# Graph network: sum aggregation with batch-normed MLP, then three graph convolutions

A Trainium2 kernel in raw Bass, and a series of changes to it. Each change is traced through the code, then its result is given.

The kernel runs four aggregation passes over groups of edges and a dense stage for each, one instruction stream per engine. The gpsimd engine gathers source rows into `ring`, the vector engine builds one-hot matrices and adds the tensor engine's per-group sums into `acc`, and the scalar engine moves results out of PSUM and evaluates activations. Node rows are handled in chunks of CHUNK columns that alternate between the two halves of buffers such as `xs`, `us` and `ts` and between the two banks of a PSUM pair. In the first pass the hidden activations are stored to `h_d` while batch statistics are collected, and are loaded back into `hs` afterwards to be normalised. All order between engines and DMAs comes from counting semaphores, such as `s_hs`, `s_hst`, `d["v"]`, `d["tt"]` and `d["self"]`, whose targets are computed from the chunk or group number.

## The inputs

The reference program's inputs, by name, type and shape:

~~~text
x: float32 [6250, 256]
src: int32 [106250]
dst: int32 [106250]
L0_gnn_W1: float32 [256, 1024]
L0_gnn_b1: float32 [1024]
L0_gnn_gamma: float32 [1024]
L0_gnn_beta: float32 [1024]
L0_gnn_W2: float32 [1024, 256]
L0_gnn_b2: float32 [256]
L1_gnn_W1: float32 [256, 256]
L1_gnn_b1: float32 [256]
L1_gnn_W2: float32 [256, 256]
L1_gnn_b2: float32 [256]
L1_gnn_W3: float32 [256, 256]
L1_gnn_b3: float32 [256]
~~~

## The kernel

This version passes the check below.

~~~python
from contextlib import ExitStack
import concourse.bass as bass
from concourse import mybir
F32 = mybir.dt.float32
I32 = mybir.dt.int32
U32 = mybir.dt.uint32
ALU = mybir.AluOpType
ACT = mybir.ActivationFunctionType
AX_X = mybir.AxisListType.X
P = 128
TILES = 8
SLOTS = 4
LAG = 2
WIN = 128
CHUNK = 256
PAD_DST = 8192
EPS = 1e-5
def gnn_kernel(nc, x, src, dst, w1, b1, gamma, beta, w2, b2, wl, bl, out):
    N, D = x.shape
    E = src.shape[0]
    HID = w1.shape[1]
    DH, HT = D // P, HID // P
    GE = TILES * P
    NG = -(-E // GE)
    TAIL = E - (NG - 1) * GE
    NWIN = -(-N // WIN)
    NCOL = max(N, NWIN * WIN) + WIN
    NB = -(-N // P)
    NCH = N // CHUNK
    REM = N - NCH * CHUNK
    BPC = CHUNK // P
    NP = NG // (2 * SLOTS)
    REST = 2 * (NP - LAG)
    assert NG % (2 * SLOTS) == 0 and NG <= P and NCH % 2 == 0 and 0 < REM <= P and D == 2 * P and HT % 2 == 0
    assert NCH - REST == 2
    assert N < PAD_DST - WIN
    x1_d = nc.dram_tensor("x1_d", (N, D), F32).ap()
    tables = [nc.dram_tensor(f"table{i}_d", (N, D), F32).ap() for i in range(2)]
    h_d = nc.dram_tensor("h_d", ((NCH + 1) * P, HT * CHUNK), F32).ap()
    with ExitStack() as ctx:
        def sb(name, shape, dt=F32):
            return ctx.enter_context(nc.sbuf_tensor(name, shape, dt))
        def sem(name):
            return ctx.enter_context(nc.semaphore(name))
        banks = [ctx.enter_context(nc.psum_tensor(f"bank{i}", [P, 512], F32)) for i in range(8)]
        iota = sb("iota", [P, P])
        iota1 = sb("iota1", [P, P])
        iotap = sb("iotap", [P, 1])
        ident = sb("ident", [P, P])
        before = sb("before", [NG, NG])
        ones = sb("ones", [P, 1])
        eps = sb("eps", [P, 1])
        w1_s = sb("w1_s", [P, DH, HID])
        w2_s = sb("w2_s", [P, HT, D])
        wraw = sb("wraw", [P, 3, DH, D])
        wt_s = sb("wt_s", [P, 3, DH, D])
        bnrow = sb("bnrow", [3 * HT, P])
        bncol = sb("bncol", [P, 3 * HT])
        bias_bc = sb("bias_bc", [P, 4, D])
        idx = sb("idx", [P, NG, TILES], I32)
        rel = sb("rel", [P, NG + 1, TILES])
        dst1 = sb("dst1", [P, NG, TILES])
        ctl = sb("ctl", [1, NG, 4], I32)
        early = sb("early", [1, 1], I32)
        least = sb("least", [1, NG])
        late = sb("late", [1, 3, NG])
        acc = sb("acc", [P, DH, NCOL])
        degrow = sb("degrow", [1, NCOL])
        ring = sb("ring", [P, SLOTS, TILES, D])
        idxbuf = sb("idxbuf", [P, SLOTS, TILES], I32)
        hot = sb("hot", [P, 2, TILES, WIN])
        hotx = sb("hotx", [P, TILES, WIN])
        relx = sb("relx", [P, 2, TILES])
        deg = sb("deg", [NB, P])
        degsum = sb("degsum", [P, NB])
        degroot = sb("degroot", [P, NB])
        dinv = sb("dinv", [P, NB])
        stats = sb("stats", [P, HT, NCH + 1, 6])
        bnmv = sb("bnmv", [P, HT, 2])
        bntmp = sb("bntmp", [P, 3, HT])
        bnscale = sb("bnscale", [P, HT])
        bnbias = sb("bnbias", [P, HT])
        xs = sb("xs", [P, 2, BPC, D])
        x1s = sb("x1s", [P, 2, BPC, D])
        ts = sb("ts", [P, 2, BPC, D])
        hs = sb("hs", [P, 2, HT, CHUNK])
        us = sb("us", [P, 2, DH, CHUNK])
        yt = sb("yt", [P, BPC, D])
        lnst = sb("lnst", [P, BPC, 6])
        lnmv = sb("lnmv", [P, BPC, 2])
        lnstd = sb("lnstd", [P, BPC])
        lnrec = sb("lnrec", [P, BPC])
        flat = ring[:, :, :, :].rearrange("p s t d -> p (s t d)")
        def stage(i):
            return flat[0:NG, i * GE:(i + 1) * GE]
        dst_i, src_i = stage(0).bitcast(I32), stage(1).bitcast(I32)
        dst_f, src_f, rel_f, dst1_f = stage(2), stage(3), stage(4), stage(5)
        mask_f = stage(6)
        gcol = sb("gcol", [NG, 6])
        hT = flat[:, 0:2 * HT * CHUNK].rearrange("p (b m n) -> p b m n", b=2, m=HT)
        s_const = sem("s_const")
        s_edge = sem("s_edge")
        s_wts = sem("s_wts")
        s_setup = sem("s_setup")
        s_edgef = sem("s_edgef")
        s_ptr = sem("s_ptr")
        s_idx = sem("s_idx")
        s_wtp = sem("s_wtp")
        s_wtc = sem("s_wtc")
        s_xl = [sem(f"s_xl{i}") for i in range(2)]
        s_xt = sem("s_xt")
        s_own = sem("s_own")
        s_h = sem("s_h")
        s_stats = sem("s_stats")
        s_hs = sem("s_hs")
        s_hst = [sem(f"s_hst{i}") for i in range(2)]
        s_hl = [sem(f"s_hl{i}") for i in range(2)]
        s_degl = sem("s_degl")
        s_degt = sem("s_degt")
        s_deg = sem("s_deg")
        s_rt = sem("s_rt")
        s_apart = sem("s_apart")
        aggs = [{
            "idxbuf": sem(f"s_idxbuf{a}"),
            "rows": [sem(f"s_rows{a}_{q}") for q in range(SLOTS)],
            "hot": sem(f"s_hot{a}"),
            "sum": sem(f"s_sum{a}"),
            "acc": sem(f"s_acc{a}"),
            "hotx": sem(f"s_hotx{a}"), "sumx": sem(f"s_sumx{a}"), "accx": sem(f"s_accx{a}"),
        } for a in range(4)]
        dense = [{
            "chunk": sem(f"s_chunk{a}"),
            "relu": sem(f"s_relu{a}"),
            "y": sem(f"s_y{a}"),
            "v": sem(f"s_v{a}"),
            "std": sem(f"s_std{a}"),
            "xl": [sem(f"s_dxl{a}_{i}") for i in range(2)],
            "st": [sem(f"s_st{a}_{i}") for i in range(2)],
            "tt": sem(f"s_tt{a}"),
            "self": sem(f"s_self{a}"),
        } for a in range(4)]
        STEPS = [7, 2, 2, 6]
        ADDED, NORMED = 2, 4
        HP = HT // 2
        SUM0, ACC0 = SLOTS, 2
        block = ctx.enter_context(nc.Block())
        def wait(eng, s, n):
            if not isinstance(n, int) or n > 0:
                eng.wait_ge(s, n)
        def wait_apart(eng, s, n):
            wait(eng, s, n)
            if not isinstance(n, int):
                eng.sem_inc(s_apart)
        def order(eng, s):
            n = [0]
            def step(ins):
                n[0] += 1
                ins.then_inc(s, 1)
                eng.wait_ge(s, n[0])
            return step
        def if_early(eng, want):
            flag = eng.value_load(early[0:1, 0:1], min_val=0, max_val=1)
            return eng.If(flag > 0) if want else eng.If(flag < 1)
        def passes(eng, group, retire, rest, ahead=False):
            both = 2 * SLOTS
            behind = SLOTS if ahead else 0
            def some(i, gs):
                for g in gs:
                    group(i * both + g, g % SLOTS, i * 2 + g // SLOTS)
            if ahead:
                some(0, range(both))
            with eng.Fori(1 if ahead else 0, LAG + 1) as i:
                some(i, range(both))
            with if_early(eng, True):
                for u in range(2):
                    retire(u, u, 0, both * (LAG + 1) - behind)
            with eng.Fori(LAG + 1, NP) as i:
                for u in range(2):
                    some(i, range(u * SLOTS, (u + 1) * SLOTS))
                    with if_early(eng, True):
                        retire(i * 2 + (u - 2 * LAG), u, i - LAG, i * both + ((u + 1) * SLOTS - behind))
            with if_early(eng, False):
                for u in range(2):
                    retire(u, u, 0, NG)
                with eng.Fori(1, REST // 2) as i:
                    for u in range(2):
                        retire(i * 2 + u, u, i, NG)
            rest()
        LAST = [(NCH - 2, 0, CHUNK, NCH // 2 - 1), (NCH - 1, 1, CHUNK, NCH // 2 - 1), (NCH, 0, REM, NCH // 2)]
        def chunks(eng, body):
            for u in range(2):
                body(u, u, CHUNK, 0)
            with eng.Fori(1, NCH // 2) as i:
                for u in range(2):
                    body(i * 2 + u, u, CHUNK, i)
            body(NCH, 0, REM, NCH // 2)
        def cols(c, n):
            return bass.ds(c * CHUNK, n)
        def blocks(n):
            return [(b, min(P, n - b * P)) for b in range(-(-n // P))]
        def rows_of(t, c, n):
            v = t[bass.ds(c * CHUNK, n), :]
            return v.rearrange("(b p) d -> p b d", p=P) if n == CHUNK else v
        def tile_of(buf, u, n):
            return buf[:, u, :, :] if n == CHUNK else buf[0:n, u, 0, :]
        def halves(bank, n):
            return bank[:, :].rearrange("p (h n) -> p h n", h=DH)[:, :, 0:n]
        def stored(eng, a, per):
            eng.wait_ge(dense[a]["st"][0], 16 * per * (NCH // 2 + 1))
            eng.wait_ge(dense[a]["st"][1], 16 * per * (NCH // 2))
        @block.sync
        def _(sp):
            sp.wait_ge(s_const, 1)
            for t, e in ((dst_i, dst), (src_i, src)):
                sp.dma_start(t[0:NG - 1, :], e[0:(NG - 1) * GE].rearrange("(g e) -> g e", e=GE)).then_inc(s_edge, 16)
                sp.dma_start(t[NG - 1:NG, 0:TAIL], e[(NG - 1) * GE:E].rearrange("(a e) -> a e", a=1)).then_inc(s_edge, 16)
            sp.dma_start(w1_s[:, :, :], w1.rearrange("(h p) n -> p h n", p=P)).then_inc(s_wts, 16)
            sp.dma_start(w2_s[:, :, :], w2.rearrange("(m p) n -> p m n", p=P)).then_inc(s_wts, 16)
            for l in range(3):
                sp.dma_start(wraw[:, l, :, :], wl[l].rearrange("(h p) n -> p h n", p=P)).then_inc(s_wts, 16)
            for i, v in enumerate((b1, gamma, beta)):
                sp.dma_start(bnrow[i * HT:(i + 1) * HT, :], v.rearrange("(m p) -> m p", p=P)).then_inc(s_wts, 16)
            for i, v in enumerate((b2, *bl)):
                sp.dma_start(bias_bc[:, i, :], v.rearrange("(a n) -> a n", a=1).to_broadcast([P, D])).then_inc(s_wts, 16)
            def hidden_at(c):
                return h_d[bass.ds(c * P, P), :]
            def store_hidden(c, u):
                sp.wait_ge(s_hs, c * HP + HP)
                sp.dma_start(hidden_at(c), hs[:, u, :, :].rearrange("p m n -> p (m n)")).then_inc(s_hst[u], 16)
            def hidden_io(c, u, n, i):
                wait(sp, s_xt, c - 1)
                sp.dma_start(tile_of(xs, u, n), rows_of(x, c, n)).then_inc(s_xl[u], 16)
                if not isinstance(c, int) or c > 0:
                    store_hidden(c - 1, 1 - u)
            chunks(sp, hidden_io)
            store_hidden(NCH, 0)
            sp.wait_ge(aggs[0]["acc"], ACC0 + NG)
            sp.wait_ge(s_const, 2)
            full = (NB - 1) * P
            sp.dma_start(deg[0:NB - 1, :], degrow[0:1, 0:full]).then_inc(s_degl, 16)
            sp.dma_start(deg[NB - 1:NB, 0:N - full], degrow[0:1, full:N]).then_inc(s_degl, 16)
            def dense_io(a, source, stores):
                d, K = dense[a], STEPS[a]
                def load(c, u, n, i):
                    if a == 0:
                        wait(sp, d["relu"], c - 1)
                        sp.dma_start(hs[:, u, :, :].rearrange("p m n -> p (m n)"), hidden_at(c)).then_inc(s_hl[u], 16)
                    if source is not None:
                        wait(sp, d["v"], (c - 2) * K + ADDED)
                        sp.dma_start(tile_of(xs, u, n), rows_of(source, c, n)).then_inc(d["xl"][u], 16)
                def store(c, u, n):
                    sp.wait_ge(d["v"], c * K + K)
                    for buf, t in stores:
                        sp.dma_start(rows_of(t, c, n), tile_of(buf, u, n)).then_inc(d["st"][u], 16)
                def body(c, u, n, i):
                    load(c, u, n, i)
                    if not isinstance(c, int) or c > 0:
                        store(c - 1, 1 - u, CHUNK)
                chunks(sp, body)
                store(NCH, 0, REM)
            sp.wait_ge(s_hst[0], 16 * (NCH // 2 + 1))
            sp.wait_ge(s_hst[1], 16 * (NCH // 2))
            dense_io(0, x, ((x1s, x1_d), (ts, tables[0])))
            dense_io(1, None, ((ts, tables[1]),))
            dense_io(2, None, ((ts, tables[0]),))
            dense_io(3, x1_d, ((x1s, out),))
            stored(sp, 3, 1)
        @block.gpsimd
        def _(pool):
            first = TAIL // P * P
            pool.memset(src_i[:, first:GE], 0)
            pool.memset(dst_i[:, first:GE], PAD_DST).then_inc(s_const, 1)
            pool.memset(degrow[:, :], 0.0)
            pool.memset(deg[:, :], 0.0)
            for t, base, step, cm in ((iota, 0, 1, 0), (iota1, 1, 1, 0), (iotap, 0, 0, 1)):
                pool.iota(t[:, :], pattern=[[step, t.shape[1]]], base=base, channel_multiplier=cm,
                          allow_small_or_imprecise_dtypes=True)
            pool.iota(least[:, :], pattern=[[CHUNK, NG // SLOTS], [0, SLOTS]], base=(1 - 2 * LAG) * CHUNK,
                      channel_multiplier=0, allow_small_or_imprecise_dtypes=True)
            pool.memset(rel[:, NG, :], float(PAD_DST))
            pool.memset(ones[:, :], 1.0)
            pool.memset(eps[:, :], EPS).then_inc(s_const, 1)
            def gather(a, table):
                g = aggs[a]
                with pool.Fori(0, NG // SLOTS) as i:
                    for q in range(SLOTS):
                        k = i * SLOTS + q
                        pool.wait_ge(g["sum"], SUM0 + k + 1 - SLOTS)
                        wait_apart(pool, g["idxbuf"], k + 1)
                        for j in range(TILES):
                            at = bass.IndirectOffsetOnAxis(ap=idxbuf[:, q, j:j + 1].bitcast(U32), axis=0)
                            pool.indirect_dma_start(out=ring[:, q, j, :], out_offset=None, in_=table[:, :],
                                                    in_offset=at).then_inc(g["rows"][q], 16)
            gather(0, x)
            stored(pool, 0, 2)
            gather(1, tables[0])
            stored(pool, 1, 1)
            gather(2, tables[1])
            stored(pool, 2, 1)
            gather(3, tables[0])
        @block.scalar
        def _(act):
            def own_term(a, c, u, n):
                d = dense[a]
                wait_apart(act, d["tt"], c + 1)
                act.copy(acc[:, :, cols(c, n)], halves(banks[u], n)).then_inc(d["self"], 1)
            def roots(a, c, n):
                d = dense[a]
                rows, nb = min(n, P), len(blocks(n))
                act.wait_ge(d["v"], c * STEPS[a] + NORMED)
                act.activation(lnstd[0:rows, 0:nb], lnmv[0:rows, 0:nb, 1], ACT.Sqrt,
                               bias=eps[0:rows, :]).then_inc(d["std"], 1)
            def keep_hidden(c, u, n, i):
                wait(act, s_hst[u], i * 16)
                for pr in range(HP):
                    act.wait_ge(s_stats, c * HP + pr + 1)
                    act.copy(hs[:, u, 2 * pr:2 * pr + 2, 0:n],
                             banks[pr % 2][:, :].rearrange("p (e n) -> p e n", e=2)[:, :, 0:n]).then_inc(s_hs, 1)
            def take(a, c, u, n, need):
                d = dense[a]
                wait(act, d["y"], c - 1)
                wait_apart(act, aggs[a]["acc"], ACC0 + need)
                act.copy(us[:, u, :, 0:n], acc[:, :, cols(c, n)]).then_inc(d["chunk"], 1)
            def finish(a, c, u, n, i):
                if a == 0:
                    keep_hidden(c, u, n, i)
                elif a < 3:
                    own_term(a, c, u, n)
                else:
                    roots(a, c, n)
            def aggregate(a):
                g = aggs[a]
                def group(k, q, i):
                    wait(act, g["rows"][q], i * (16 * TILES))
                    act.copy(idxbuf[:, q, :], idx[:, k, :]).then_inc(g["idxbuf"], 1)
                def retire(c, u, i, need):
                    if a > 0:
                        take(a, c, u, CHUNK, need)
                    if not isinstance(c, int) or c > 0:
                        finish(a, c - 1, 1 - u, CHUNK, i if u else i - 1)
                def rest():
                    if a > 0:
                        take(a, *LAST[0][0:3], NG)
                    finish(a, REST - 1, 1, CHUNK, REST // 2 - 1)
                    if a > 0:
                        take(a, *LAST[1][0:3], NG)
                    finish(a, *LAST[0])
                    if a > 0:
                        take(a, *LAST[2][0:3], NG)
                    finish(a, *LAST[1])
                    finish(a, *LAST[2])
                passes(act, group, retire, rest, ahead=True)
            act.wait_ge(s_idx, 8)
            for l in range(3):
                act.wait_ge(s_wtp, l + 1)
                act.copy(wt_s[:, l, :, :], halves(banks[2 + l], D)).then_inc(s_wtc, 1)
            act.wait_ge(s_wtp, 4)
            act.copy(bncol[:, :], banks[7][:, 0:3 * HT]).then_inc(s_wtc, 1)
            aggregate(0)
            act.wait_ge(s_deg, 1)
            act.activation(degroot[:, :], degsum[:, :], ACT.Sqrt).then_inc(s_rt, 1)
            act.wait_ge(s_deg, 3)
            act.activation(bntmp[:, 0, :], bnmv[:, :, 1], ACT.Sqrt, bias=eps[:, :]).then_inc(s_rt, 1)
            act.wait_ge(s_deg, 9)
            def mlp(c, u, n, i):
                d = dense[0]
                act.wait_ge(s_hl[u], i * 16 + 16)
                wait(act, d["y"], c - 1)
                for m in range(HT):
                    ins = act.activation(hT[:, u, m, 0:n], hs[:, u, m, 0:n], ACT.Relu,
                                         scale=bnscale[:, m:m + 1], bias=bnbias[:, m:m + 1])
                ins.then_inc(d["relu"], 1)
                if not isinstance(c, int) or c > 1:
                    own_term(0, c - 2, u, CHUNK)
                if not isinstance(c, int) or c > 0:
                    roots(0, c - 1, CHUNK)
            chunks(act, mlp)
            own_term(0, NCH - 1, 1, CHUNK)
            roots(0, NCH, REM)
            own_term(0, NCH, 0, REM)
            for a in range(1, 4):
                aggregate(a)
        @block.tensor
        def _(pe):
            pe.wait_ge(s_edgef, 1)
            for i, t in enumerate((src_f, rel_f, dst1_f)):
                for j in range(TILES):
                    ins = pe.transpose(banks[2 * i + j // 4][:, (j % 4) * P:(j % 4) * P + NG],
                                       t[:, j * P:(j + 1) * P], ident[0:NG, 0:NG])
                    if j % 4 == 3:
                        ins.then_inc(s_ptr, 1)
            pe.matmul(banks[6][0:1, 0:NG], gcol[:, 0:1], ident[0:NG, 0:NG], start=True, stop=True)
            pe.matmul(banks[6][0:1, P:P + NG], gcol[:, 3:4], ident[0:NG, 0:NG], start=True, stop=True)
            pe.matmul(banks[6][0:1, 2 * P:2 * P + NG], gcol[:, 3:4], before[:, :], start=True, stop=True).then_inc(s_ptr, 1)
            pe.wait_ge(s_idx, 8)
            pe.wait_ge(s_wts, 16 * 12)
            for l in range(3):
                for ih in range(DH):
                    for oh in range(DH):
                        at = ih * D + oh * P
                        ins = pe.transpose(banks[2 + l][:, at:at + P], wraw[:, l, oh, ih * P:(ih + 1) * P], ident[:, :])
                ins.then_inc(s_wtp, 1)
            pe.transpose(banks[7][:, 0:3 * HT], bnrow[:, :], ident[0:3 * HT, 0:3 * HT]).then_inc(s_wtp, 1)
            pe.wait_ge(s_wtc, 4)
            def sums(a, bank, rows, hots, signal):
                if a == 0:
                    for j in range(TILES):
                        pe.matmul(bank[0:1, DH * WIN:DH * WIN + WIN], ones[:, :], hots[:, j, :],
                                  start=(j == 0), stop=(j == TILES - 1))
                for h in range(DH):
                    for j in range(TILES):
                        ins = pe.matmul(bank[:, h * WIN:(h + 1) * WIN], rows[:, j, h * P:(h + 1) * P], hots[:, j, :],
                                        start=(j == 0), stop=(j == TILES - 1))
                ins.then_inc(signal, 1)
            def transpose(buf, bank, u, n):
                for b, rows in blocks(n):
                    for h in range(DH):
                        at = h * CHUNK + b * P
                        ins = pe.transpose(bank[:, at:at + rows], buf[0:rows, u, b, h * P:(h + 1) * P],
                                           ident[0:rows, 0:rows])
                return ins
            def hidden(c, u, n, i):
                pe.wait_ge(s_xl[u], i * 16 + 16)
                transpose(xs, banks[2 + u], u, n).then_inc(s_xt, 1)
                pe.wait_ge(s_own, c + 1)
                for pr in range(HP):
                    wait(pe, s_hs, c * HP + pr - 1)
                    for e in range(2):
                        m = 2 * pr + e
                        for h in range(DH):
                            ins = pe.matmul(banks[pr % 2][:, e * CHUNK:e * CHUNK + n], w1_s[:, h, m * P:(m + 1) * P],
                                            acc[:, h, cols(c, n)], start=(h == 0), stop=(h == DH - 1))
                    ins.then_inc(s_h, 1)
            def transpose_rows(a, c, u, n):
                d = dense[a]
                pe.wait_ge(d["v"], c * STEPS[a] + STEPS[a])
                wait(pe, d["self"], c - 1 if a > 0 else c)
                transpose(ts, banks[u], u, n).then_inc(d["tt"], 1)
            def layer(a, c, u, n):
                d = dense[a]
                pe.wait_ge(d["chunk"], c + 1)
                wait(pe, d["v"], (c - 2) * STEPS[a] + 1)
                for b, rows in blocks(n):
                    for h in range(DH):
                        ins = pe.matmul(banks[2 + u][0:rows, b * D:(b + 1) * D], us[:, u, h, b * P:b * P + rows],
                                        wt_s[:, a - 1, h, :], start=(h == 0), stop=(h == DH - 1))
                ins.then_inc(d["y"], 1)
            def aggregate(a):
                g = aggs[a]
                pe.sem_inc(g["sum"], SUM0)
                def group(k, q, i):
                    wide = pe.value_load(ctl[0:1, k, 1:2], min_val=0, max_val=1)
                    pe.wait_ge(g["hot"], k + 1)
                    pe.wait_ge(g["rows"][q], i * (16 * TILES) + 16 * TILES)
                    with pe.If(wide > 0):
                        done = pe.value_load(ctl[0:1, k, 2:3], min_val=0, max_val=NWIN * NG)
                        with pe.Fori(0, NWIN) as w:
                            pe.wait_ge(g["hotx"], done + w + 1)
                            sums(a, banks[7], ring[:, q, :, :], hotx, g["sumx"])
                    pe.wait_ge(g["acc"], ACC0 + k - 1)
                    sums(a, banks[5 + q % 2], ring[:, q, :, :], hot[:, q % 2, :, :], g["sum"])
                def retire(c, u, i, done):
                    if a == 0:
                        hidden(c, u, CHUNK, i)
                    else:
                        layer(a, c, u, CHUNK)
                        if a < 3:
                            transpose_rows(a, c, u, CHUNK)
                def rest():
                    if a == 0:
                        for chunk in LAST:
                            hidden(*chunk)
                        return
                    layer(a, *LAST[0][0:3])
                    layer(a, *LAST[1][0:3])
                    if a < 3:
                        transpose_rows(a, *LAST[0][0:3])
                    layer(a, *LAST[2][0:3])
                    if a < 3:
                        transpose_rows(a, *LAST[1][0:3])
                        transpose_rows(a, *LAST[2][0:3])
                passes(pe, group, retire, rest)
            aggregate(0)
            pe.wait_ge(s_degl, 32)
            pe.transpose(banks[4][:, 0:NB], deg[:, :], ident[0:NB, 0:NB]).then_inc(s_degt, 1)
            def mlp(c, u, n, i):
                d = dense[0]
                pe.wait_ge(d["relu"], c + 1)
                wait(pe, d["v"], (c - 2) * STEPS[0] + 1)
                for b, rows in blocks(n):
                    for m in range(HT):
                        ins = pe.matmul(banks[2 + u][0:rows, b * D:(b + 1) * D], hT[:, u, m, b * P:b * P + rows],
                                        w2_s[:, m, :], start=(m == 0), stop=(m == HT - 1))
                    if b == 0:
                        if not isinstance(c, int) or c > 0:
                            transpose_rows(0, c - 1, 1 - u, CHUNK)
                ins.then_inc(d["y"], 1)
            chunks(pe, mlp)
            transpose_rows(0, NCH, 0, REM)
            for a in range(1, 4):
                aggregate(a)
        @block.vector
        def _(dve):
            step = order(dve, s_setup)
            dve.wait_ge(s_const, 2)
            dve.tensor_scalar(before[:, :], iota[0:NG, 0:NG], iotap[0:NG, :], float(NWIN), ALU.is_gt, ALU.mult)
            dve.tensor_scalar(ident[:, :], iota[:, :], iotap[:, :], None, ALU.is_equal)
            dve.wait_ge(s_edge, 64)
            dve.tensor_copy(src_f, src_i)
            step(dve.tensor_copy(dst_f, dst_i))
            dve.tensor_reduce(gcol[:, 0:1], dst_f, AX_X, ALU.min)
            step(dve.scalar_tensor_tensor(out=mask_f, in0=dst_f, scalar=float(PAD_DST), in1=dst_f, op0=ALU.is_lt,
                                          op1=ALU.mult))
            step(dve.tensor_reduce(gcol[:, 1:2], mask_f, AX_X, ALU.max))
            dve.tensor_scalar(rel_f, dst_f, gcol[:, 0:1], None, ALU.subtract)
            dve.tensor_scalar(dst1_f, dst_f, 1.0, None, ALU.add)
            step(dve.tensor_tensor(gcol[:, 2:3], gcol[:, 1:2], gcol[:, 0:1], ALU.subtract))
            dve.tensor_scalar(gcol[:, 3:4], gcol[:, 2:3], float(WIN), None, ALU.is_ge).then_inc(s_edgef, 1)
            for n, t in enumerate((idx, rel, dst1)):
                for e in range(2):
                    dve.wait_ge(s_ptr, 2 * n + e + 1)
                    dve.tensor_copy(t[:, 0:NG, 4 * e:4 * e + 4].rearrange("p g t -> p t g"),
                                    banks[2 * n + e][:, :].rearrange("p (t g) -> p t g", g=P)[:, :, 0:NG]).then_inc(s_idx, 1)
            dve.wait_ge(s_ptr, 7)
            dve.tensor_copy(ctl[:, :, 0:3].rearrange("p g c -> p c g"),
                            banks[6][0:1, 0:3 * P].rearrange("p (c g) -> p c g", g=P)[:, :, 0:NG]).then_inc(s_idx, 1)
            dve.tensor_tensor(late[:, 0, :], least[:, :], banks[6][0:1, 0:NG], ALU.is_gt)
            dve.drain()
            dve.tensor_tensor(late[:, 1, :], late[:, 0, :], banks[6][0:1, P:P + NG], ALU.add)
            dve.drain()
            dve.tensor_reduce(late[:, 2, 0:1], late[:, 1, :], AX_X, ALU.max)
            dve.drain()
            dve.tensor_scalar(early[:, :], late[:, 2, 0:1], 0.5, None, ALU.is_lt).then_inc(s_idx, 1)
            dve.memset(acc[:, :, :], 0.0).then_inc(s_setup, 1)
            def one_hot(out, at, numbers):
                return dve.tensor_tensor(out, at.unsqueeze(2).to_broadcast([P, TILES, WIN]),
                                         numbers[:, :].unsqueeze(1).to_broadcast([P, TILES, WIN]), ALU.is_equal)
            def add(a, start, bank):
                if a == 0:
                    to = degrow[0:1, bass.ds(start, WIN)]
                    dve.tensor_tensor(to, to, bank[0:1, DH * WIN:DH * WIN + WIN], ALU.add)
                to = acc[:, :, bass.ds(start, WIN)]
                return dve.tensor_tensor(to, to, bank[:, 0:DH * WIN].rearrange("p (h n) -> p h n", h=DH), ALU.add)
            def hidden(c, u, n, i, done):
                dve.wait_ge(s_xt, c + 1)
                dve.wait_ge(aggs[0]["acc"], ACC0 + done)
                to = acc[:, :, cols(c, n)]
                dve.tensor_tensor(to, to, halves(banks[2 + u], n), ALU.add).then_inc(s_own, 1)
                for pr in range(HP):
                    dve.wait_ge(s_h, c * HP + pr + 1)
                    for e in range(2):
                        ins = dve.bn_stats(stats[:, 2 * pr + e, c, :], banks[pr % 2][:, e * CHUNK:e * CHUNK + n])
                    ins.then_inc(s_stats, 1)
            def aggregate(a):
                g = aggs[a]
                dve.sem_inc(g["acc"], ACC0)
                def hot_of(k, slot):
                    dve.wait_ge(g["sum"], SUM0 + k - 1)
                    one_hot(hot[:, slot, :, :], rel[:, k, :], iota).then_inc(g["hot"], 1)
                def group(k, q, i):
                    start = dve.value_load(ctl[0:1, k, 0:1], min_val=0, max_val=N - 1)
                    wide = dve.value_load(ctl[0:1, k, 1:2], min_val=0, max_val=1)
                    hot_of(k + 1, (q + 1) % 2)
                    wait_apart(dve, g["acc"], ACC0 + k)
                    with dve.If(wide > 0):
                        done = dve.value_load(ctl[0:1, k, 2:3], min_val=0, max_val=NWIN * NG)
                        dve.scalar_tensor_tensor(out=relx[:, 0, :], in0=rel[:, k, :], scalar=float(WIN),
                                                 in1=dst1[:, k, :], op0=ALU.is_ge, op1=ALU.mult)
                        dve.drain()
                        dve.tensor_scalar(relx[:, 1, :], relx[:, 0, :], float(WIN), None, ALU.add)
                        dve.drain()
                        with dve.Fori(0, NWIN) as w:
                            dve.tensor_scalar(relx[:, 1, :], relx[:, 1, :], -float(WIN), None, ALU.add)
                            dve.drain()
                            one_hot(hotx[:, :, :], relx[:, 1, :], iota1).then_inc(g["hotx"], 1)
                            dve.wait_ge(g["sumx"], done + w + 1)
                            add(a, w * WIN, banks[7]).then_inc(g["accx"], 1)
                            dve.wait_ge(g["accx"], done + w + 1)
                    dve.wait_ge(g["sum"], SUM0 + k + 1)
                    add(a, start, banks[5 + q % 2]).then_inc(g["acc"], 1)
                def retire(c, u, i, done):
                    if a == 0:
                        hidden(c, u, CHUNK, i, done)
                    else:
                        rows_done(a, c, u, CHUNK, i)
                def rest():
                    for chunk in LAST:
                        if a == 0:
                            hidden(*chunk, NG)
                        else:
                            rows_done(a, *chunk)
                hot_of(0, 0)
                passes(dve, group, retire, rest)
            def rows_done(a, c, u, n, i):
                d, K = dense[a], STEPS[a]
                rows, bs = min(n, P), blocks(n)
                nb = len(bs)
                r = slice(0, rows)
                bank = banks[2 + u][r, 0:nb * D].rearrange("p (b d) -> p b d", d=D)
                y = yt[r, 0:nb, :]
                at = [0]
                def step(*ins, apart=False):
                    at[0] += 1
                    ins[-1].then_inc(d["v"], 1)
                    (wait_apart if apart or at[0] == K else wait)(dve, d["v"], c * K + at[0])
                def scale(b):
                    return dinv[r, bass.ds(c * BPC + b, 1)]
                dve.wait_ge(d["y"], c + 1)
                if a == 0:
                    step(dve.tensor_tensor(y, bank, bias_bc[r, 0:1, :].to_broadcast([rows, nb, D]), ALU.add))
                else:
                    step(*[dve.scalar_tensor_tensor(out=yt[r, b, :], in0=bank[:, b, :], scalar=scale(b),
                                                    in1=bias_bc[r, a, :], op0=ALU.mult, op1=ALU.add) for b in range(nb)])
                if a in (1, 2):
                    wait(dve, d["st"][u], i * 16)
                    wait(dve, d["tt"], c - 1)
                    step(*[dve.tensor_scalar(ts[r, u, b, :], yt[r, b, :], 0.0, scale(b), ALU.max, ALU.mult)
                           for b in range(nb)])
                    return
                dve.wait_ge(d["xl"][u], i * 16 + 16)
                step(dve.scalar_tensor_tensor(out=y, in0=y, scalar=0.0, in1=xs[r, u, 0:nb, :], op0=ALU.max, op1=ALU.add))
                step(*[dve.bn_stats(lnst[r, b, :], yt[r, b, :]) for b in range(nb)], apart=True)
                step(*[dve.bn_aggr(lnmv[r, b, :], lnst[r, b, :]) for b in range(nb)])
                dve.wait_ge(d["std"], c + 1)
                step(dve.reciprocal(lnrec[r, 0:nb], lnstd[r, 0:nb]))
                wait(dve, d["st"][u], i * (32 if a == 0 else 16))
                step(*[dve.tensor_scalar(x1s[r, u, b, :], yt[r, b, :], lnmv[r, b, 0:1], lnrec[r, b:b + 1],
                                         ALU.subtract, ALU.mult) for b in range(nb)])
                if a == 0:
                    wait(dve, d["tt"], c - 1)
                    step(*[dve.tensor_scalar(ts[r, u, b, :], x1s[r, u, b, :], scale(b), None, ALU.mult)
                           for b in range(nb)])
            dve.wait_ge(s_setup, 5)
            dve.wait_ge(s_idx, 8)
            aggregate(0)
            step = order(dve, s_deg)
            dve.wait_ge(s_degt, 1)
            step(dve.tensor_scalar(degsum[:, :], banks[4][:, 0:NB], 1.0, None, ALU.add))
            dve.wait_ge(s_rt, 1)
            step(dve.reciprocal(dinv[:, :], degroot[:, :]))
            dve.wait_ge(s_stats, HP * (NCH + 1))
            for m in range(HT):
                ins = dve.bn_aggr(bnmv[:, m, :], stats[:, m, :, :].rearrange("p c s -> p (c s)"))
            step(ins)
            dve.wait_ge(s_wtc, 4)
            dve.wait_ge(s_rt, 2)
            b1_c, gamma_c, beta_c = (bncol[:, i * HT:(i + 1) * HT] for i in range(3))
            step(dve.reciprocal(bntmp[:, 1, :], bntmp[:, 0, :]))
            step(dve.tensor_tensor(bnscale[:, :], bntmp[:, 1, :], gamma_c, ALU.mult))
            step(dve.tensor_tensor(bntmp[:, 0, :], bnmv[:, :, 0], b1_c, ALU.add))
            step(dve.tensor_tensor(bntmp[:, 2, :], b1_c, bntmp[:, 0, :], ALU.subtract))
            step(dve.tensor_tensor(bntmp[:, 1, :], bntmp[:, 2, :], bnscale[:, :], ALU.mult))
            step(dve.tensor_tensor(bnbias[:, :], bntmp[:, 1, :], beta_c, ALU.add))
            chunks(dve, lambda c, u, n, i: rows_done(0, c, u, n, i))
            for a in range(1, 4):
                dve.wait_ge(dense[a - 1]["self"], NCH + 1)
                aggregate(a)
_INS = ['x', 'src', 'dst', 'L0_gnn_W1', 'L0_gnn_b1', 'L0_gnn_gamma', 'L0_gnn_beta', 'L0_gnn_W2', 'L0_gnn_b2',
        'L1_gnn_W1', 'L1_gnn_b1', 'L1_gnn_W2', 'L1_gnn_b2', 'L1_gnn_W3', 'L1_gnn_b3']
def kernel(**inputs):
    import numpy as _np
    import concourse.bacc as _bacc
    from concourse import mybir as _mybir
    from concourse.bass_utils import run_bass_kernel_spmd as _run
    nc = _bacc.Bacc("TRN2", target_bir_lowering=False, num_devices=1)
    arrays, t = {}, {}
    for name in _INS:
        a = _np.ascontiguousarray(inputs[name])
        arrays[f"in_{name}_dram"] = a
        t[name] = nc.dram_tensor(f"in_{name}_dram", a.shape, _mybir.dt.from_np(a.dtype), kind="ExternalInput").ap()
    out = nc.dram_tensor("out_0_dram", t["x"].shape, _mybir.dt.float32, kind="ExternalOutput").ap()
    gnn_kernel(nc, t["x"], t["src"], t["dst"], t["L0_gnn_W1"], t["L0_gnn_b1"], t["L0_gnn_gamma"], t["L0_gnn_beta"],
               t["L0_gnn_W2"], t["L0_gnn_b2"], [t[f"L1_gnn_W{i}"] for i in (1, 2, 3)],
               [t[f"L1_gnn_b{i}"] for i in (1, 2, 3)], out)
    r = _run(nc, [arrays], core_ids=[0])
    return r.results[0]["out_0_dram"]
~~~

## The check

Each version is built for the chip and then run in the instruction-level simulator with its race detector on. The run must end, and the outputs must be finite and agree with the reference within bounds. A version can fail by a data race (a PSUM bank conflict among them), a semaphore race, a deadlock, NaN or inf, wrong values, a read of memory that it has not written, or a refusal by the build. The simulator fills memory that was never written with NaN and refuses most reads of bytes that still belong to an earlier tile.

## Change 1, to the kernel above

~~~diff
--- before.py
+++ after.py
@@ -302,7 +302,7 @@
         def _(act):
             def own_term(a, c, u, n):
                 d = dense[a]
-                wait_apart(act, d["tt"], c + 1)
+                act.wait_ge(d["tt"], c + 1)
                 act.copy(acc[:, :, cols(c, n)], halves(banks[u], n)).then_inc(d["self"], 1)
             def roots(a, c, n):
                 d = dense[a]
@@ -313,13 +313,13 @@
             def keep_hidden(c, u, n, i):
                 wait(act, s_hst[u], i * 16)
                 for pr in range(HP):
-                    act.wait_ge(s_stats, c * HP + pr + 1)
+                    act.wait_ge(s_h, c * HP + pr + 1)
                     act.copy(hs[:, u, 2 * pr:2 * pr + 2, 0:n],
                              banks[pr % 2][:, :].rearrange("p (e n) -> p e n", e=2)[:, :, 0:n]).then_inc(s_hs, 1)
             def take(a, c, u, n, need):
                 d = dense[a]
+                act.wait_ge(aggs[a]["acc"], ACC0 + need)
                 wait(act, d["y"], c - 1)
-                wait_apart(act, aggs[a]["acc"], ACC0 + need)
                 act.copy(us[:, u, :, 0:n], acc[:, :, cols(c, n)]).then_inc(d["chunk"], 1)
             def finish(a, c, u, n, i):
                 if a == 0:
@@ -424,6 +424,7 @@
                 transpose(xs, banks[2 + u], u, n).then_inc(s_xt, 1)
                 pe.wait_ge(s_own, c + 1)
                 for pr in range(HP):
+                    wait(pe, s_stats, c * HP + pr - 1)
                     wait(pe, s_hs, c * HP + pr - 1)
                     for e in range(2):
                         m = 2 * pr + e
@@ -434,7 +435,7 @@
             def transpose_rows(a, c, u, n):
                 d = dense[a]
                 pe.wait_ge(d["v"], c * STEPS[a] + STEPS[a])
-                wait(pe, d["self"], c - 1 if a > 0 else c)
+                wait(pe, d["self"], c - 1)
                 transpose(ts, banks[u], u, n).then_inc(d["tt"], 1)
             def layer(a, c, u, n):
                 d = dense[a]
@@ -485,17 +486,17 @@
             pe.transpose(banks[4][:, 0:NB], deg[:, :], ident[0:NB, 0:NB]).then_inc(s_degt, 1)
             def mlp(c, u, n, i):
                 d = dense[0]
+                if not isinstance(c, int) or c > 1:
+                    transpose_rows(0, c - 2, u, CHUNK)
                 pe.wait_ge(d["relu"], c + 1)
                 wait(pe, d["v"], (c - 2) * STEPS[0] + 1)
                 for b, rows in blocks(n):
                     for m in range(HT):
                         ins = pe.matmul(banks[2 + u][0:rows, b * D:(b + 1) * D], hT[:, u, m, b * P:b * P + rows],
                                         w2_s[:, m, :], start=(m == 0), stop=(m == HT - 1))
-                    if b == 0:
-                        if not isinstance(c, int) or c > 0:
-                            transpose_rows(0, c - 1, 1 - u, CHUNK)
                 ins.then_inc(d["y"], 1)
             chunks(pe, mlp)
+            transpose_rows(0, NCH - 1, 1, CHUNK)
             transpose_rows(0, NCH, 0, REM)
             for a in range(1, 4):
                 aggregate(a)
@@ -602,7 +603,7 @@
                 def step(*ins, apart=False):
                     at[0] += 1
                     ins[-1].then_inc(d["v"], 1)
-                    (wait_apart if apart or at[0] == K else wait)(dve, d["v"], c * K + at[0])
+                    (wait_apart if apart else wait)(dve, d["v"], c * K + at[0])
                 def scale(b):
                     return dinv[r, bass.ds(c * BPC + b, 1)]
                 dve.wait_ge(d["y"], c + 1)
~~~

The change makes keep_hidden wait on s_h and the tensor engine also on s_stats, moves the first dense pass's transposes later, lowers its d["self"] target, reorders take's waits and drops several s_apart increments. Two things are to be checked: whether transpose_rows(0, c - 2, u, CHUNK) stays in step with own_term and ts reuse, and whether banks[pr % 2] is refilled only after bn_stats and keep_hidden finish.

`transpose_rows(0, c - 2, u, CHUNK)` waits for `d["v"]` at (c - 2) * 7 + 7, so `ts[:, u]` holds chunk c - 2. Its `d["self"]` target is c - 3, which counts the copies of chunks 0 to c - 4, and chunk c - 4 was the last user of `banks[u]`. DVE rewrites `ts` only after `d["tt"]` reaches c - 1. This place holds.

For pair q = c * HP + pr the tensor engine waits for both `s_stats` and `s_hs` at q - 1, so both readers of all pairs up to q - 2 are done before a refill. With HP even, as the kernel's own `s_hs` wait also needs, pair q - 2 is the last user of the bank, so this place holds as well.

The two readers remain to be set against each other. At chunk 0, pair 0, `s_h` becomes 1. The vector engine waits for that and runs two `bn_stats` on `banks[0]`. `keep_hidden` now waits for the same count and copies all of `banks[0]`. No semaphore passes between them. The Trainium skill's page "PSUM — Partial Sum Buffer" counts two engines reading one bank and quadrant together as a collision that corrupts the reads.

Verdict: it fails with a data race.

Result: the version failed with a data race.

~~~text
PsumBankConflict: PSUM bank conflict (core 0): Activation READ(bank0) and the earlier DVE READ(bank0) both use PSUM bank 0, partitions 0-31, and nothing orders them: the earlier instruction is DVE instruction #99 and engine Activation is only synchronized with DVE instructions through #97. Two engines may not access one 2048-byte PSUM bank within the same 32-partition quadrant at the same time, reads included and whether or not their bytes overlap (here partitions 0-127 on DVE and 0-127 on Activation): the bank is one single-ported RAM per partition and the hardware does not arbitrate. On trn2 the NEFF runs to completion and NRT reports TRAINIUM_NC_ERROR_TYPE_PSUM_COLLISION (NRT_EXEC_COMPLETED_WITH_ERR, code 1004), a colliding read can return corrupted data and a colliding Activation or DVE write is mostly dropped; measured for every pairing of a PE write, an Activation read or write and a DVE read or write in one block, clean across quadrants and across banks. Order the two with a semaphore wait, or put them on different banks. (neuron-cc's scheduler fences such pairs, in a pass concourse does not run; Tile serializes the accesses to each PSUM bank.)
[cut]
~~~

## Change 2, to the kernel above

~~~diff
--- before.py
+++ after.py
@@ -205,6 +205,8 @@
             return buf[:, u, :, :] if n == CHUNK else buf[0:n, u, 0, :]
         def halves(bank, n):
             return bank[:, :].rearrange("p (h n) -> p h n", h=DH)[:, :, 0:n]
+        def hidden_at(c):
+            return h_d[bass.ds(c * P, P), :]
         def stored(eng, a, per):
             eng.wait_ge(dense[a]["st"][0], 16 * per * (NCH // 2 + 1))
             eng.wait_ge(dense[a]["st"][1], 16 * per * (NCH // 2))
@@ -222,8 +224,6 @@
                 sp.dma_start(bnrow[i * HT:(i + 1) * HT, :], v.rearrange("(m p) -> m p", p=P)).then_inc(s_wts, 16)
             for i, v in enumerate((b2, *bl)):
                 sp.dma_start(bias_bc[:, i, :], v.rearrange("(a n) -> a n", a=1).to_broadcast([P, D])).then_inc(s_wts, 16)
-            def hidden_at(c):
-                return h_d[bass.ds(c * P, P), :]
             def store_hidden(c, u):
                 sp.wait_ge(s_hs, c * HP + HP)
                 sp.dma_start(hidden_at(c), hs[:, u, :, :].rearrange("p m n -> p (m n)")).then_inc(s_hst[u], 16)
@@ -258,8 +258,6 @@
                         store(c - 1, 1 - u, CHUNK)
                 chunks(sp, body)
                 store(NCH, 0, REM)
-            sp.wait_ge(s_hst[0], 16 * (NCH // 2 + 1))
-            sp.wait_ge(s_hst[1], 16 * (NCH // 2))
             dense_io(0, x, ((x1s, x1_d), (ts, tables[0])))
             dense_io(1, None, ((ts, tables[1]),))
             dense_io(2, None, ((ts, tables[0]),))
~~~

The change moves hidden_at to the shared helpers and removes the sync engine's two s_hst waits ahead of dense_io(0, ...). Two things are to be checked: whether the last store_hidden DMAs have finished reading hs before dense_io's first loads overwrite it, and whether each chunk's rows of h_d have landed before load reads them back.

The store of chunk NCH reads `hs[:, 0]` and that of chunk NCH - 1 reads `hs[:, 1]`; the loads of chunks 0 and 1 overwrite them with no relu wait. All four are on the sync queue and span 128 rows on both sides, so each is split alike over 16 DMA engines. The Trainium skill's page "DMA: Bandwidth & Descriptors" says that on one queue of one engine an earlier descriptor has finished reading when a later one completes. The stores read `hs` first.

`store_hidden(NCH, 0)` waits for `s_hs` at (NCH + 1) * HP, so `keep_hidden` has passed `s_hst[0]` at 16 * (NCH // 2) and `s_hst[1]` at 16 * (NCH // 2 - 1). Chunks 0 to NCH - 2 have landed in `h_d`.

For the last two, the 16 increments of the first load come one per engine, each landing after every earlier write of that engine. The scalar engine waits for those 16 before it raises `d["relu"]`, which `wait(sp, d["relu"], c - 1)` requires from chunk 2 on. These rows have landed too.

Verdict: it passes the check.

Result: the version passed the check.

## Change 3, to the kernel above

~~~diff
--- before.py
+++ after.py
@@ -318,8 +318,8 @@
                              banks[pr % 2][:, :].rearrange("p (e n) -> p e n", e=2)[:, :, 0:n]).then_inc(s_hs, 1)
             def take(a, c, u, n, need):
                 d = dense[a]
+                act.wait_ge(aggs[a]["acc"], ACC0 + need)
                 wait(act, d["y"], c - 1)
-                wait_apart(act, aggs[a]["acc"], ACC0 + need)
                 act.copy(us[:, u, :, 0:n], acc[:, :, cols(c, n)]).then_inc(d["chunk"], 1)
             def finish(a, c, u, n, i):
                 if a == 0:
@@ -424,6 +424,7 @@
                 transpose(xs, banks[2 + u], u, n).then_inc(s_xt, 1)
                 pe.wait_ge(s_own, c + 1)
                 for pr in range(HP):
+                    wait(pe, s_stats, c * HP + pr - 1)
                     wait(pe, s_hs, c * HP + pr - 1)
                     for e in range(2):
                         m = 2 * pr + e
~~~

The change makes take wait on aggs[a]["acc"] before d["y"], without the s_apart increment, and adds a wait on s_stats to the tensor engine's hidden. Two things are to be checked: whether both waits in take hold before act.copy reads acc and overwrites us[:, u], and whether the s_stats target in hidden is reachable from bn_stats on matmuls already issued.

`take` issues the wait on `aggs[a]["acc"]` at ACC0 + need, the wait on `d["y"]` at c - 1, and then `act.copy`, all in the scalar engine's stream. The first count means that `need` groups have been added to `acc`. The second covers the matmuls of chunks 0 to c - 2, the last readers of `us[:, u]`. For chunks 0 and 1 it is skipped: the previous pass's reads of `us` ended before its last `own_term`, which is earlier on this engine. Nothing is issued between the two waits, so their order adds no dependence, and `s_apart` has no waiter. This place holds.

For pair q = c * HP + pr the new target is q - 1, met by the `bn_stats` of pairs 0 to q - 2. Their matmuls were issued earlier on the tensor engine and bring `s_h` to q - 1, which is all the vector engine needs once it has raised `s_own` to c + 1, and the tensor engine has just waited for that. The `s_hs` wait on the next line, also at q - 1, counts copies that `keep_hidden` starts only after those same `s_stats` increments. The target is reachable and delays nothing further.

Verdict: it passes the check.

Result: the version passed the check.

## Change 4, on top of change 2

~~~diff
--- before.py
+++ after.py
@@ -242,9 +242,6 @@
             def dense_io(a, source, stores):
                 d, K = dense[a], STEPS[a]
                 def load(c, u, n, i):
-                    if a == 0:
-                        wait(sp, d["relu"], c - 1)
-                        sp.dma_start(hs[:, u, :, :].rearrange("p m n -> p (m n)"), hidden_at(c)).then_inc(s_hl[u], 16)
                     if source is not None:
                         wait(sp, d["v"], (c - 2) * K + ADDED)
                         sp.dma_start(tile_of(xs, u, n), rows_of(source, c, n)).then_inc(d["xl"][u], 16)
@@ -290,6 +287,12 @@
                             pool.indirect_dma_start(out=ring[:, q, j, :], out_offset=None, in_=table[:, :],
                                                     in_offset=at).then_inc(g["rows"][q], 16)
             gather(0, x)
+            pool.wait_ge(s_hst[0], 16 * (NCH // 2 + 1))
+            pool.wait_ge(s_hst[1], 16 * (NCH // 2))
+            def load_hidden(c, u, n, i):
+                wait(pool, dense[0]["relu"], c - 1)
+                pool.dma_start(hs[:, u, :, :].rearrange("p m n -> p (m n)"), hidden_at(c)).then_inc(s_hl[u], 16)
+            chunks(pool, load_hidden)
             stored(pool, 0, 2)
             gather(1, tables[0])
             stored(pool, 1, 1)
~~~

The change moves the loads of hs from h_d from the sync queue to the gpsimd queue, after gather(0, x) and after waits on both s_hst semaphores. Two things are to be checked: whether those s_hst waits cover every store_hidden DMA before load_hidden reads h_d and overwrites hs, and whether the sync engine's loads into xs still follow the last reads of xs by hidden.

`store_hidden` runs for chunks 0 to NCH and adds 16 each time. NCH is even, so NCH // 2 + 1 stores use u = 0 and NCH // 2 use u = 1. The gpsimd waits at 16 * (NCH // 2 + 1) and 16 * (NCH // 2) ask for every increment, so every store has read `hs` and landed in `h_d`. Those stores need nothing from this engine beyond its setup and `gather(0, x)`, which precede the waits. Later loads into `hs[:, u]` wait for `d["relu"]` at c - 1, which covers the activations of chunk c - 2, and `s_hl[u]` still gains 16 per chunk. The first place holds.

The last read of `xs` by `hidden` is the transpose of chunk NCH. It is followed in turn by `s_xt`, `s_own`, `s_h`, `s_stats` and `s_hs`. `store_hidden(NCH, 0)` makes the sync engine wait for `s_hs` at (NCH + 1) * HP, so that read is over before `dense_io(0, ...)` loads chunks 0 and 1. From chunk 2 on, `d["v"]` at (c - 2) * 7 + 2 follows the step that reads `xs[:, u]`. The removed relu wait protected `hs`, not `xs`.

Verdict: it passes the check.

Result: the version passed the check.

## Change 5, to the kernel above

~~~diff
--- before.py
+++ after.py
@@ -434,7 +434,7 @@
             def transpose_rows(a, c, u, n):
                 d = dense[a]
                 pe.wait_ge(d["v"], c * STEPS[a] + STEPS[a])
-                wait(pe, d["self"], c - 1 if a > 0 else c)
+                wait(pe, d["self"], c - 1)
                 transpose(ts, banks[u], u, n).then_inc(d["tt"], 1)
             def layer(a, c, u, n):
                 d = dense[a]
~~~

In transpose_rows, the first dense pass now waits for d["self"] to reach c - 1 where it waited for c, as the other passes do. Two things are to be checked: whether own_term has finished reading chunk c - 2 from banks[u] when the transpose overwrites it, and whether d["self"] rises in chunk order, so that c - 1 covers exactly the earlier user of that bank.

In the first dense pass chunks alternate between `banks[0]` and `banks[1]`, so the previous user of `banks[u]` is chunk c - 2. `own_term` adds 1 to `d["self"]` on the completion of the copy that reads the bank. A count of c - 1 needs the copies of chunks 0 to c - 2, so that bank is free. Chunk c - 1 may still be read, but from `banks[1 - u]`, a different bank. For chunks 0 and 1 the targets -1 and 0 ask for nothing. There the earlier readers were `bn_stats` and `keep_hidden`. The wait on `d["v"]` follows both: `rows_done` starts after `dve.wait_ge(s_stats, HP * (NCH + 1))` and needs activations queued behind the scalar engine's copies. This place holds.

The scalar engine's `mlp` calls `own_term(0, c - 2, u, CHUNK)` for c from 2 to NCH, and the calls for NCH - 1 and NCH follow. All of these run on one strict FIFO engine, so `d["self"]` rises in chunk order and c - 1 stands for exactly chunks 0 to c - 2. A lower target also adds no blocking.

Verdict: it passes the check.

Result: the version passed the check.
